# Phase 2 reworked: residual tile double-buffered, second halves of the gate and output projections moved onto the z PSUM pair, split and finish steps reordered across units

A Trainium2 kernel in raw Bass, reviewed for correctness before it was run.

## The reference

~~~python
import numpy as np
import jax
import jax.numpy as jnp
def _softmax(x, axis=-1):
    return jax.nn.softmax(x, axis=axis)
def _gelu(x):
    return jax.nn.gelu(x, approximate=True)
def _silu(x):
    return jax.nn.silu(x)
def _sigmoid(x):
    return jax.nn.sigmoid(x)
def _layernorm(x, axis=-1, eps=1e-05):
    m = jnp.mean(x, axis=axis, keepdims=True)
    v = jnp.var(x, axis=axis, keepdims=True)
    return (x - m) / jnp.sqrt(v + eps)
def _scatter_add(tgt, idx, src, axis=0):
    return tgt.at[idx].add(src)
def _segment_sum(src, seg, n):
    return jax.ops.segment_sum(src, seg, n)
kernel_name = 'mk_prb_d1_jaxref_r4_26b9dd'
def setup_inputs(seed: int=0):
    np.random.seed(seed)
    _w = jnp.asarray
    def _L0_attn_setup():
        import jax, jax.numpy as jnp
        import numpy as np
        B, N, D, H = (2, 512, 256, 16)
        DH = D // H
        EPS = 1e-05
        def _lrpe(t, theta, n):
            idx = jnp.arange(n, dtype=t.dtype).reshape(1, n, 1)
            th = theta * idx
            return jnp.concatenate([t * jnp.cos(th), t * jnp.sin(th)], axis=-1)
        key = jax.random.key(seed)
        ks = jax.random.split(key, 8)
        x = jax.random.normal(ks[0], (B, N, D), dtype=jnp.float32)
        context = jax.random.normal(ks[1], (B, N, D), dtype=jnp.float32)
        Wqkvu = jax.random.normal(ks[2], (4 * D, D), dtype=jnp.float32) * 0.02
        bqkvu = jax.random.normal(ks[3], (4 * D,), dtype=jnp.float32) * 0.02
        Wout = jax.random.normal(ks[4], (D, D), dtype=jnp.float32) * 0.02
        bout = jax.random.normal(ks[5], (D,), dtype=jnp.float32) * 0.02
        theta = (10000.0 ** (-2.0 / D * jnp.arange(D, dtype=jnp.float32))).reshape(H, 1, DH)
        ln_w = jnp.ones((D,), dtype=jnp.float32)
        ln_b = jnp.zeros((D,), dtype=jnp.float32)
        return {'x': x, 'context': context, 'Wqkvu': Wqkvu, 'bqkvu': bqkvu, 'Wout': Wout, 'bout': bout, 'theta': theta, 'ln_w': ln_w, 'ln_b': ln_b}
    _L0_attn_in = _L0_attn_setup()
    def _L0_ffn_setup():
        import jax, jax.numpy as jnp
        import numpy as np
        DIM = 256
        def _reference_tuple_inner(x, W_r, W_k, W_v, mu_r, mu_k):
            B, T, C = x.shape
            x_prev = jnp.concatenate([jnp.zeros((B, 1, C), x.dtype), x[:, :-1, :]], axis=1)
            xr = mu_r * x + (1.0 - mu_r) * x_prev
            xk = mu_k * x + (1.0 - mu_k) * x_prev
            r = jax.nn.sigmoid(jnp.einsum('btc,dc->btd', xr, W_r))
            k = jnp.einsum('btc,dc->btd', xk, W_k)
            k_act = jnp.square(jax.nn.relu(k))
            out = r * jnp.einsum('btc,dc->btd', k_act, W_v)
            new_state = x[:, -1, :]
            return (out, new_state)
        key = jax.random.key(seed)
        ks = jax.random.split(key, 6)
        B, T, C = (8, 512, DIM)
        x = jax.random.normal(ks[0], (B, T, C), dtype=jnp.float32)
        s = 1.0 / np.sqrt(C)
        W_r = jax.random.uniform(ks[1], (C, C), jnp.float32, -s, s)
        W_k = jax.random.uniform(ks[2], (C, C), jnp.float32, -s, s)
        W_v = jax.random.uniform(ks[3], (C, C), jnp.float32, -s, s)
        mu_r = jax.random.uniform(ks[4], (C,), jnp.float32)
        mu_k = jax.random.uniform(ks[5], (C,), jnp.float32)
        return {'x': x, 'W_r': W_r, 'W_k': W_k, 'W_v': W_v, 'mu_r': mu_r, 'mu_k': mu_k}
    _L0_ffn_in = _L0_ffn_setup()
    _d = {'L0_attn_x': _L0_attn_in['x'], 'L0_attn_context': _L0_attn_in['context'], 'L0_attn_Wqkvu': _L0_attn_in['Wqkvu'], 'L0_attn_bqkvu': _L0_attn_in['bqkvu'], 'L0_attn_Wout': _L0_attn_in['Wout'], 'L0_attn_bout': _L0_attn_in['bout'], 'L0_attn_theta': _L0_attn_in['theta'], 'L0_attn_ln_w': _L0_attn_in['ln_w'], 'L0_attn_ln_b': _L0_attn_in['ln_b'], 'L0_ffn_W_r': _L0_ffn_in['W_r'], 'L0_ffn_W_k': _L0_ffn_in['W_k'], 'L0_ffn_W_v': _L0_ffn_in['W_v'], 'L0_ffn_mu_r': _L0_ffn_in['mu_r'], 'L0_ffn_mu_k': _L0_ffn_in['mu_k']}
    _x0 = _d['L0_attn_x']
    _d['L0_attn_x'] = jax.random.normal(jax.random.fold_in(jax.random.key(seed), 1), (2, 2048, 256), dtype=_x0.dtype)
    del _x0
    return _d
def reference(L0_attn_x, L0_attn_context, L0_attn_Wqkvu, L0_attn_bqkvu, L0_attn_Wout, L0_attn_bout, L0_attn_theta, L0_attn_ln_w, L0_attn_ln_b, L0_ffn_W_r, L0_ffn_W_k, L0_ffn_W_v, L0_ffn_mu_r, L0_ffn_mu_k):
    def _L0_attn_ref(x, context, Wqkvu, bqkvu, Wout, bout, theta, ln_w, ln_b):
        import jax, jax.numpy as jnp
        import numpy as np
        B, N, D, H = (2, 512, 256, 16)
        DH = D // H
        EPS = 1e-05
        def _lrpe(t, theta, n):
            idx = jnp.arange(n, dtype=t.dtype).reshape(1, n, 1)
            th = theta * idx
            return jnp.concatenate([t * jnp.cos(th), t * jnp.sin(th)], axis=-1)
        b, n, d = x.shape
        qkvu = x @ Wqkvu.T + bqkvu
        q, k, v, u = jnp.split(qkvu, 4, axis=-1)
        tohead = lambda t: t.reshape(b, n, H, DH).transpose(0, 2, 1, 3)
        q, k, v = (tohead(q), tohead(k), tohead(v))
        q = jax.nn.silu(q)
        k = jax.nn.silu(k)
        q = _lrpe(q, theta, n)
        k = _lrpe(k, theta, n)
        qk = jnp.einsum('bhmd,bhnd->bhmn', q, k)
        out = jnp.einsum('bhmn,bhne->bhme', qk, v)
        out = out.transpose(0, 2, 1, 3).reshape(b, n, d)
        mu = jnp.mean(out, axis=-1, keepdims=True)
        var = jnp.var(out, axis=-1, keepdims=True)
        out = (out - mu) * jax.lax.rsqrt(var + EPS) * ln_w + ln_b
        out = u * out
        return out @ Wout.T + bout
    def _L0_ffn_ref(x, W_r, W_k, W_v, mu_r, mu_k):
        import jax, jax.numpy as jnp
        import numpy as np
        DIM = 256
        def _reference_tuple_inner(x, W_r, W_k, W_v, mu_r, mu_k):
            B, T, C = x.shape
            x_prev = jnp.concatenate([jnp.zeros((B, 1, C), x.dtype), x[:, :-1, :]], axis=1)
            xr = mu_r * x + (1.0 - mu_r) * x_prev
            xk = mu_k * x + (1.0 - mu_k) * x_prev
            r = jax.nn.sigmoid(jnp.einsum('btc,dc->btd', xr, W_r))
            k = jnp.einsum('btc,dc->btd', xk, W_k)
            k_act = jnp.square(jax.nn.relu(k))
            out = r * jnp.einsum('btc,dc->btd', k_act, W_v)
            new_state = x[:, -1, :]
            return (out, new_state)
        return _reference_tuple_inner(x, W_r, W_k, W_v, mu_r, mu_k)[0]
    x = L0_attn_x
    xn = _layernorm(x, axis=-1)
    x = x + _L0_attn_ref(xn, L0_attn_context, L0_attn_Wqkvu, L0_attn_bqkvu, L0_attn_Wout, L0_attn_bout, L0_attn_theta, L0_attn_ln_w, L0_attn_ln_b) + _L0_ffn_ref(xn, L0_ffn_W_r, L0_ffn_W_k, L0_ffn_W_v, L0_ffn_mu_r, L0_ffn_mu_k)
    return x
_drawn_inputs = setup_inputs
def setup_inputs(seed=0):
    import zlib
    import numpy as np
    out = dict(_drawn_inputs(seed))
    spreads = {'L0_attn_ln_w': (1.0, 0.6), 'L0_attn_ln_b': (0.0, 0.754)}
    factors = {'L0_attn_bqkvu': 2.781, 'L0_attn_bout': 2.728, 'L0_ffn_W_r': 3.186, 'L0_ffn_mu_r': 6.408}
    for name, (base, spread) in spreads.items():
        noise = np.random.default_rng([zlib.crc32(name.encode()), seed]).standard_normal(out[name].shape)
        drawn = base * np.exp(spread * noise) if base else spread * noise
        out[name] = jnp.asarray(drawn.astype(out[name].dtype))
    for name, factor in factors.items():
        out[name] = (out[name] * factor).astype(out[name].dtype)
    return out
~~~

## The kernel before

This version passed the check below.

Parts that the change does not touch are left out, as marked.

~~~python
from contextlib import ExitStack
import concourse.bass as bass
import numpy as np
from concourse import mybir
F32 = mybir.dt.float32
F32R = mybir.dt.float32r
U32 = mybir.dt.uint32
ALU = mybir.AluOpType
ACT = mybir.ActivationFunctionType
P = 128
EPS = 1e-5
TWO_PI_HI = 6.28125
TWO_PI_LO = float(np.float32(2 * np.pi - 6.28125))
INV_TWO_PI = float(np.float32(1 / (2 * np.pi)))
ROUND = float(1.5 * 2**23)
PI_BELOW = 3.1415925
def lrpe_block_kernel(nc, x, w_qkvu_t, b_qkvu, w_out_t, b_out, theta, ln_w, ln_b,
                      w_r_t, w_k_t, w_v_t, mu_r, mu_k, consts, out):
    B, N, D = x.shape
    C = D // P
    BLK = 512
    T = BLK // P
    NP = N // BLK
    NT = N // P
    G = 64
    SMALL_LOADS = 8
# ... lines 27 to 29 left out
    with ExitStack() as ctx:
        def sb(name, shape, dt=F32, stack=None):
            return (stack or ctx).enter_context(nc.sbuf_tensor(name, shape, dt))
        def sem(name):
            return ctx.enter_context(nc.semaphore(name))
# ... lines 35 to 73 left out
        b_raw = q_t[0:1, 0, 0, 0:D]
        two = ExitStack()
        kv_bd = sb("kv_bd", [P, B, 2, C, P], stack=two)
        q_rot = sb("q_rot", [P, 2, C, BLK], stack=two)
        diff = sb("diff", [P, C, BLK], stack=two)
        x_mix = sb("x_mix", [P, C, BLK], stack=two)
        xk_hi = sb("xk_hi", [P, C, BLK], F32R, stack=two)
        xk_lo = sb("xk_lo", [P, C, BLK], F32R, stack=two)
        xr_hi = sb("xr_hi", [P, C, BLK], F32R, stack=two)
        xr_lo = sb("xr_lo", [P, C, BLK], F32R, stack=two)
        k_relu = sb("k_relu", [P, BLK], stack=two)
        k_sq = sb("k_sq", [P, BLK], stack=two)
        ka_hi = sb("ka_hi", [P, C, BLK], F32R, stack=two)
        ka_lo = sb("ka_lo", [P, C, BLK], F32R, stack=two)
        z = sb("z", [P, T, D], stack=two)
        z_aff = sb("z_aff", [P, C, BLK], stack=two)
        u_in = sb("u_in", [P, C, BLK], stack=two)
        gated = sb("gated", [P, C, BLK], stack=two)
        g_hi = sb("g_hi", [P, C, BLK], F32R, stack=two)
        g_lo = sb("g_lo", [P, C, BLK], F32R, stack=two)
        r_tanh = sb("r_tanh", [P, T, D], stack=two)
        y = sb("y", [P, B, T, D], stack=two)
        x_res = sb("x_res", [P, T, D], stack=two)
        b_out_bc = sb("b_out_bc", [P, D], stack=two)
        two.close()
        u_dram = nc.dram_tensor("u_dram", [B, C, P, N], F32, kind="Internal").ap()
        bank = [ctx.enter_context(nc.psum_tensor(f"bank{i}", [P, BLK], F32)) for i in range(4)]
        pair_a = ctx.enter_context(nc.psum_tensor("pair_a", [P, 2, BLK], F32))
        pair_b = ctx.enter_context(nc.psum_tensor("pair_b", [P, 2, BLK], F32))
        k_ps, v_ps, rot_ps, kv_ps = bank
        xn_ps, qu_ps = pair_a, pair_b
        r_ps, kf_ps, vf_ps, w_ps = bank
        o_ps, z_ps = pair_a, pair_b
        x_loaded = [sem(f"x_loaded{b}") for b in range(B)]
        w_loaded = [sem("w_kv_loaded"), sem("w_qu_loaded")]
        consts_loaded = sem("consts_loaded")
        small_loaded = sem("small_loaded")
        mix_loaded = sem("mix_loaded")
        bout_loaded = sem("bout_loaded")
        zeroed = sem("zeroed")
        w_hi_ready, w_lo_ready = sem("w_hi_ready"), sem("w_lo_ready")
        dve_step = sem("dve_step")
        pool_step = sem("pool_step")
# ... lines 117 to 130 left out
        k_rot_ready = sem("k_rot_ready")
        kv_done, kv_added = sem("kv_done"), sem("kv_added")
        rot_ready = sem("rot_ready")
        rot_transposed, rot_t_ready = sem("rot_transposed"), sem("rot_t_ready")
        kv_bd_zeroed = sem("kv_bd_zeroed")
        kv_turned, kv_bd_ready = sem("kv_turned"), sem("kv_bd_ready")
        diff_ready = sem("diff_ready")
        xk_raw_ready, xk_split = sem("xk_raw_ready"), sem("xk_split")
# ... lines 139 to 143 left out
        z_transposed = sem("z_transposed")
        aff_ready, gated_ready = sem("aff_ready"), sem("gated_ready")
        kf_done, relu_done, k_sq_ready = sem("kf_done"), sem("relu_done"), sem("k_sq_ready")
        ka_hi_ready, ka_lo_ready = sem("ka_hi_ready"), sem("ka_lo_ready")
        g_hi_ready, g_lo_ready = sem("g_hi_ready"), sem("g_lo_ready")
        u_loaded = sem("u_loaded")
        r_done, tanh_ready = sem("r_done"), sem("tanh_ready")
        vf_done, rv_ready = sem("vf_done"), sem("rv_ready")
        w_done, y_ready = sem("w_done"), sem("y_ready")
        res_loaded = sem("res_loaded")
        xb_ready, y_part = sem("xb_ready"), sem("y_part")
        stored = [sem(f"stored{b}") for b in range(B)]
        block = ctx.enter_context(nc.Block())
        def turns(eng, body):
            body(0, False)
            with eng.Fori(1, NP - 1) as p:
                body(p, False)
            body(NP - 1, True)
        def wait_for(eng, semaphore, count):
            if not (isinstance(count, int) and count <= 0):
                eng.wait_ge(semaphore, count)
        def unit(p, b):
            return 2 * p + b
        def next_unit(p, b):
            return (p, 1) if b == 0 else (p + 1, 0)
        def unit_before(p, b):
            return (p, 0) if b == 1 else (p - 1, 1)
        def has_before(p, b):
            return not (isinstance(p, int) and p == 0 and b == 0)
        def tokens(p, shift=0):
            return bass.ds(p * BLK + shift, BLK)
        @block.sync
        def _(sp):
            sp.dma_start(x_in[:, 0], x_v[0, 0]).then_inc(x_loaded[0], 16)
            w_v = w_qkvu_t.rearrange("(c p) n -> p c n", p=P)
            sp.dma_start(w_raw[:, :, 0:2 * D], w_v[:, :, 0:2 * D]).then_inc(w_loaded[0], 16)
            sp.dma_start(x_in[:, 1], x_v[1, 0]).then_inc(x_loaded[1], 16)
            sp.dma_start(w_raw[:, :, 2 * D:], w_v[:, :, 2 * D:]).then_inc(w_loaded[1], 16)
            sp.wait_ge(w_hi_ready, 2)
            sp.wait_ge(w_lo_ready, 2)
            for i, w in enumerate((w_r_t, w_k_t, w_v_t, w_out_t)):
                sp.dma_start(mix_raw[:, i], w.rearrange("(c p) n -> p c n", p=P)).then_inc(mix_loaded, 16)
            def phase1(p, last):
                for b in range(B):
                    u = unit(p, b)
                    if not last:
                        sp.wait_ge(xn_transposed, u + 1)
                        sp.dma_start(x_in[:, b], x_v[b, bass.ds(p + 1, 1)].rearrange("o i t c -> i (o t) c")
                                     ).then_inc(x_loaded[b], 16)
                    sp.wait_ge(u_ready, 2 * u + 2)
                    sp.dma_start(u_dram[b, :, :, tokens(p)].rearrange("c p n -> p c n"), u_out[:, b]
                                 ).then_inc(u_spilled[b], 16)
            turns(sp, phase1)
            for b in range(B):
                sp.wait_ge(u_spilled[b], 16 * NP)
            sp.wait_ge(kv_added, B * NP)
            sp.dma_start(b_out_bc[:], b_out.to_broadcast([P, D])).then_inc(bout_loaded, 16)
            def store(p, b, u):
                sp.wait_ge(y_ready, 2 * u + 2)
                sp.dma_start(out_v[b, bass.ds(p, 1)].rearrange("o i t c -> i (o t) c"), y[:, b]
                             ).then_inc(stored[b], 16)
            def phase2(p, last):
                for b in range(B):
                    u = unit(p, b)
                    wait_for(sp, y_part, 2 * u)
                    sp.dma_start(x_res[:], x_v[b, bass.ds(p, 1)].rearrange("o i t c -> i (o t) c")
                                 ).then_inc(res_loaded, 16)
                    wait_for(sp, gated_ready, 2 * u)
                    sp.dma_start(u_in[:], u_dram[b, :, :, tokens(p)].rearrange("c p n -> p c n")
                                 ).then_inc(u_loaded, 16)
                    if has_before(p, b):
                        store(*unit_before(p, b), u - 1)
            turns(sp, phase2)
            store(NP - 1, B - 1, B * NP - 1)
            for b in range(B):
                sp.wait_ge(stored[b], 16 * NP)
        @block.gpsimd
        def _(pool):
            nc.gpsimd.memset(neg_half[:], -0.5).then_inc(pool_step, 1)
            nc.gpsimd.memset(kv_acc[:], 0.0).then_inc(zeroed, 1)
            nc.gpsimd.memset(xn_t[:, :, :, 0:1], 0.0).then_inc(zeroed, 1)
            nc.gpsimd.memset(neg_one[:], -1.0).then_inc(pool_step, 1)
            nc.gpsimd.memset(eps[:], EPS).then_inc(pool_step, 1)
            pool.wait_ge(pool_step, 3)
            def rstd_of(b, ready, base):
                nc.gpsimd.tensor_tensor(rstd[:, b], mv[:, b, :, 1], eps[:], ALU.add).then_inc(pool_step, 1)
                nc.gpsimd.tensor_tensor(nmr[:, b], mv[:, b, :, 0], neg_one[:], ALU.mult).then_inc(pool_step, 1)
                pool.wait_ge(pool_step, base + 2)
                nc.gpsimd.tensor_tensor(rstd[:, b], rstd[:, b], neg_half[:], ALU.pow).then_inc(pool_step, 1)
                pool.wait_ge(pool_step, base + 3)
                nc.gpsimd.tensor_tensor(nmr[:, b], nmr[:, b], rstd[:, b], ALU.mult).then_inc(ready, 1)
            def phase1(p, last):
                for b in range(B):
                    u = unit(p, b)
                    pool.wait_ge(mv_ready, u + 1)
                    rstd_of(b, rstd_ready, 3 + 3 * u)
                    if isinstance(p, int) and p == 0:
                        half = slice(b * 2 * D, (b + 1) * 2 * D)
                        pool.wait_ge(w_hi_ready, b + 1)
                        nc.gpsimd.tensor_tensor(w_lo[:, :, half], w_raw[:, :, half], w_hi[:, :, half].bitcast(F32),
                                                ALU.subtract).then_inc(w_lo_ready, 1)
            turns(pool, phase1)
            pool.wait_ge(mix_hi_ready, 1)
            nc.gpsimd.tensor_tensor(mix_lo[:], mix_raw, mix_hi[:].bitcast(F32), ALU.subtract).then_inc(mix_lo_ready, 1)
            pool.wait_ge(rot_ready, 2 * NP)
            nc.gpsimd.memset(kv_bd[:], 0.0).then_inc(kv_bd_zeroed, 1)
            pool.wait_ge(mix_lo_ready, 1)
            pool.wait_ge(kv_added, B * NP)
            pool.wait_ge(xn_t_ready, B * NP)
            def make_diff(p, b, u):
                wait_for(pool, xr_raw_ready, u)
                nc.gpsimd.tensor_tensor(diff[:], xn_t[:, :, b, tokens(p, 1)], xn_t[:, :, b, tokens(p)],
                                        ALU.subtract).then_inc(diff_ready, 1)
            def xr_low(u):
                pool.wait_ge(xr_raw_ready, u + 1)
                pool.wait_ge(xr_split, 2 * u + 1)
                nc.gpsimd.tensor_tensor(xr_lo[:], x_mix[:], xr_hi[:].bitcast(F32), ALU.subtract).then_inc(xr_split, 1)
            make_diff(0, 0, 0)
            xr_low(0)
            pool.wait_ge(bout_loaded, 16)
            def phase2(p, last):
                for b in range(B):
                    u = unit(p, b)
                    end = last and b == 1
                    if not end:
                        make_diff(*next_unit(p, b), u + 1)
                    pool.wait_ge(res_loaded, 16 * (u + 1))
                    nc.gpsimd.tensor_tensor(x_res[:], x_res[:], b_out_bc[:].unsqueeze(1).to_broadcast([P, T, D]),
                                            ALU.add).then_inc(xb_ready, 1)
                    pool.wait_ge(mv2_ready, u + 1)
                    rstd_of(b, rstd2_ready, 3 + 3 * B * NP + 3 * u)
                    if not end:
                        xr_low(u + 1)
                    pool.wait_ge(xb_ready, u + 1)
                    for j in range(2):
                        pool.wait_ge(rv_ready, 2 * u + j + 1)
                        nc.gpsimd.tensor_tensor(y[:, b, 2 * j:2 * j + 2], y[:, b, 2 * j:2 * j + 2],
                                                x_res[:, 2 * j:2 * j + 2], ALU.add).then_inc(y_part, 1)
            turns(pool, phase2)
        @block.scalar
        def _(act):
            act.dma_start(const[:], consts).then_inc(consts_loaded, 16)
            act.dma_start(theta_bc[:], theta.to_broadcast([P, D])).then_inc(consts_loaded, 16)
            nc.scalar.preload_act_table_set("silu_and_others")
            act.dma_start(b_raw, b_qkvu[:, 0:D]).then_inc(small_loaded, 16)
            act.dma_start(b_v_bc[:], b_qkvu[:, D:2 * D].to_broadcast([P, D])).then_inc(small_loaded, 16)
            col = lambda a: a.rearrange("o (c p) -> p (o c)", p=P)
            with nc.allow_non_contiguous_dma(reason="six columns of a few hundred bytes"):
                for dst, src in ((bq, col(b_qkvu[:, 2 * D:3 * D])), (bu, col(b_qkvu[:, 3 * D:4 * D])),
                                 (lnw, col(ln_w)), (lnb, col(ln_b)), (mur, col(mu_r)), (muk, col(mu_k))):
                    act.dma_start(dst, src).then_inc(small_loaded, 16)
            def keep_xn_t(p, b, u):
                act.wait_ge(xn_transposed, u + 1)
                nc.scalar.activation(xn_t[:, :, b, tokens(p, 1)], xn_ps[:], ACT.Copy).then_inc(xn_t_ready, 1)
            def sin_cos(n):
                act.wait_ge(angle_step, 7 * (n + 1))
                nc.scalar.activation(rot[:, 1], angle[:, 0], ACT.Sin).then_inc(rot_ready, 1)
                nc.scalar.activation(rot[:, 0], angle[:, 1], ACT.Sin, bias=half_pi[:], scale=-1.0).then_inc(rot_ready, 1)
            def keep_rot_t(p, j, count):
                act.wait_ge(rot_transposed, count + 1)
                nc.scalar.activation(rot_t[:, j // C, j % C, tokens(p)], rot_ps[:], ACT.Copy).then_inc(rot_t_ready, 1)
            for i in range(2):
                act.wait_ge(w_loaded[i], 16)
                half = slice(i * 2 * D, (i + 1) * 2 * D)
                nc.scalar.activation(w_hi[:, :, half], w_raw[:, :, half], ACT.Copy).then_inc(w_hi_ready, 1)
                if i == 0:
                    act.wait_ge(zeroed, 4)
# ... lines 311 to 313 left out
            def phase1(p, last):
                for b in range(B):
# ... lines 316 to 336 left out
                    keep_rot_t(p, 2 * b + 1, 4 * p + 2 * b + 1)
                    if last and b == 0:
                        act.wait_ge(mix_loaded, 16 * 4)
                        nc.scalar.activation(mix_raw[:, 2], mix_raw[:, 2], ACT.Copy, scale=0.5).then_inc(mix_halved, 1)
                        act.wait_ge(mix_halved, 1)
                        nc.scalar.activation(mix_hi[:], mix_raw, ACT.Copy).then_inc(mix_hi_ready, 1)
                if not last:
                    act.wait_ge(k_rot_ready, 2 * unit(p, 1) + 2)
                    sin_cos(p + 1)
            turns(act, phase1)
            def split_xr(u):
                act.wait_ge(xr_raw_ready, u + 1)
                wait_for(act, r_done, 2 * u)
                nc.scalar.activation(xr_hi[:], x_mix[:], ACT.Copy).then_inc(xr_split, 1)
            def split_xk(u):
                act.wait_ge(xk_raw_ready, u + 1)
                wait_for(act, kf_done, 2 * u)
                nc.scalar.activation(xk_hi[:], x_mix[:], ACT.Copy).then_inc(xk_split, 1)
            def gate(u, j):
                act.wait_ge(r_done, 2 * u + j + 1)
                wait_for(act, rv_ready, 2 * u)
                nc.scalar.activation(r_tanh[:, 2 * j:2 * j + 2], r_ps[:].rearrange("p (t n) -> p t n", t=2),
                                     ACT.Tanh, scale=0.5).then_inc(tanh_ready, 1)
            def phase2(p, last):
                for b in range(B):
                    u = unit(p, b)
                    end = last and b == 1
                    for c in range(C):
                        act.wait_ge(kf_done, 2 * u + c + 1)
                        wait_for(act, ka_hi_ready, 2 * u + c)
                        nc.scalar.activation(k_relu[:], kf_ps[:], ACT.Relu).then_inc(relu_done, 1)
                        act.wait_ge(relu_done, 2 * u + c + 1)
                        wait_for(act, ka_lo_ready, 2 * u + c)
                        nc.scalar.activation(k_sq[:], k_relu[:], ACT.Square).then_inc(k_sq_ready, 1)
                        wait_for(act, vf_done, 2 * u)
                        nc.scalar.activation(ka_hi[:, c], k_relu[:], ACT.Square).then_inc(ka_hi_ready, 1)
                    gate(u, 0)
                    if not end:
                        split_xk(u + 1)
                    act.wait_ge(rstd2_ready, u + 1)
                    wait_for(act, z_transposed, u)
                    for t in range(T):
                        ins = nc.scalar.activation(z[:, t], o_ps[:, t // 2, (t % 2) * D:(t % 2 + 1) * D], ACT.Identity,
                                                   bias=nmr[:, b, t:t + 1], scale=rstd[:, b, t:t + 1])
                    ins.then_inc(z_ready, 1)
                    gate(u, 1)
                    for c in range(C):
                        act.wait_ge(z_transposed, u + 1)
                        wait_for(act, gated_ready, 2 * u)
                        nc.scalar.activation(z_aff[:, c], z_ps[:, c], ACT.Identity, bias=lnb[:, c:c + 1],
                                             scale=lnw[:, c:c + 1]).then_inc(aff_ready, 1)
                    if not end:
                        split_xr(u + 1)
                    for c in range(C):
                        act.wait_ge(gated_ready, 2 * u + c + 1)
                        wait_for(act, w_done, 2 * u)
                        nc.scalar.activation(g_hi[:, c], gated[:, c], ACT.Copy).then_inc(g_hi_ready, 1)
            act.wait_ge(kv_added, B * NP)
            split_xk(0)
            split_xr(0)
            turns(act, phase2)
        @block.vector
        def _(dve):
            count = [0]
            def then(ins):
                count[0] += 1
                ins.then_inc(dve_step, 1)
                dve.wait_ge(dve_step, count[0])
            nc.vector.memset(half_pi[:], float(np.float32(np.pi / 2))).then_inc(zeroed, 1)
            nc.vector.memset(ones_r[:].bitcast(F32), 1.0).then_inc(zeroed, 1)
            then(nc.vector.memset(b_row[:].bitcast(F32), 0.0))
# ... lines 408 to 416 left out
            def norm1(b, u):
                dve.wait_ge(rstd_ready, u + 1)
                for t in range(T):
                    ins = nc.vector.tensor_scalar(x_in[:, b, t], x_in[:, b, t], mv[:, b, t, 0:1], rstd[:, b, t:t + 1],
                                                  ALU.subtract, ALU.mult)
                ins.then_inc(xn_ready, 1)
            def split(p, b, u):
# ... lines 424 to 427 left out
                nc.vector.tensor_tensor(xn_lo[:, b], xn_t[:, :, b, tokens(p, 1)], xn_hi[:, b].bitcast(F32),
                                        ALU.subtract).then_inc(split_ready, 1)
            ANGLE_STEPS = 7
            def angles(n, first, end):
                a, k = angle[:, 0], angle[:, 1]
                steps = (
# ... lines 434 to 458 left out
            def add_kv(b, u):
                dve.wait_ge(kv_done, u + 1)
                nc.vector.tensor_tensor(kv_acc[:, b], kv_acc[:, b],
                                        kv_ps[:, 0:C * 2 * G].rearrange("p (c s g) -> p c s g", c=C, s=2),
                                        ALU.add).then_inc(kv_added, 1)
            def add_bias_v(u, j):
                dve.wait_ge(v_proj, 2 * u + j + 1)
                wait_for(dve, kv_done, u)
                nc.vector.tensor_tensor(v_sb[:, 2 * j:2 * j + 2], v_ps[:].rearrange("p (t n) -> p t n", t=2),
                                        b_v_bc[:].unsqueeze(1).to_broadcast([P, 2, D]), ALU.add).then_inc(v_ready, 1)
            dve.wait_ge(consts_loaded, 32)
            angles(0, 0, 3)
# ... lines 471 to 475 left out
            then(nc.vector.tensor_copy(b_row[0:1], b_raw))
            nc.vector.tensor_tensor(b_row[32:33], b_raw, b_row[0:1].bitcast(F32), ALU.subtract).then_inc(b_row_ready, 1)
            dve.wait_ge(zeroed, 4)
            split(0, 0, 0)
# ... lines 480 to 504 left out
            for b in range(B):
                dve.wait_ge(kv_turned, b + 1)
                turned = bank[b][:, 0:C * P].rearrange("p (c e) -> p c e", c=C)
                for cs in range(2):
# ... lines 509 to 512 left out
                ins.then_inc(kv_bd_ready, 1)
            def rotate_q(p, b, u, *parts):
                wait_for(dve, o_done, 2 * u)
                for cs in parts:
                    nc.vector.tensor_tensor(q_rot[:, cs], q_t[:, :, b, tokens(p)], rot_t[:, cs, :, tokens(p)],
                                            ALU.mult).then_inc(q_rot_ready, 1)
            def mixed(mu, p, b, u, ready):
                dve.wait_ge(diff_ready, u + 1)
                for c in range(C):
                    ins = nc.vector.scalar_tensor_tensor(x_mix[:, c], diff[:, c], mu[:, c:c + 1],
                                                         xn_t[:, c, b, tokens(p)], ALU.mult, ALU.add)
                ins.then_inc(ready, 1)
            def xk_raw(p, b, u):
                wait_for(dve, xr_split, 2 * u)
                mixed(muk, p, b, u, xk_raw_ready)
            def xk_low(u):
                dve.wait_ge(xk_split, 2 * u + 1)
                nc.vector.tensor_tensor(xk_lo[:], x_mix[:], xk_hi[:].bitcast(F32), ALU.subtract).then_inc(xk_split, 1)
            def xr_raw(p, b, u):
                dve.wait_ge(xk_split, 2 * u + 2)
                mixed(mur, p, b, u, xr_raw_ready)
            def ka_low(u, c):
                dve.wait_ge(k_sq_ready, 2 * u + c + 1)
                dve.wait_ge(ka_hi_ready, 2 * u + c + 1)
                nc.vector.tensor_tensor(ka_lo[:, c], k_sq[:], ka_hi[:, c].bitcast(F32), ALU.subtract
                                        ).then_inc(ka_lo_ready, 1)
            def finish(p, b, u, j):
                dve.wait_ge(w_done, 2 * u + j + 1)
                dve.wait_ge(y_part, 2 * u + j + 1)
                nc.vector.tensor_tensor(y[:, b, 2 * j:2 * j + 2], w_ps[:].rearrange("p (t n) -> p t n", t=2),
                                        y[:, b, 2 * j:2 * j + 2], ALU.add).then_inc(y_ready, 1)
            dve.wait_ge(q_ready, 2 * B * NP)
            dve.wait_ge(u_ready, 2 * B * NP)
            dve.wait_ge(rot_t_ready, 4 * NP)
            xk_raw(0, 0, 0)
            rotate_q(0, 0, 0, 0, 1)
            xk_low(0)
            xr_raw(0, 0, 0)
            def phase2(p, last):
                for b in range(B):
                    u = unit(p, b)
                    end = last and b == 1
                    def gate_v(j):
                        dve.wait_ge(vf_done, 2 * u + j + 1)
                        dve.wait_ge(tanh_ready, 2 * u + j + 1)
                        if j == 0:
                            wait_for(dve, stored[b], 16 * p)
                        nc.vector.scalar_tensor_tensor(y[:, b, 2 * j:2 * j + 2], r_tanh[:, 2 * j:2 * j + 2], 1.0,
                                                       vf_ps[:].rearrange("p (t n) -> p t n", t=2),
                                                       ALU.add, ALU.mult).then_inc(rv_ready, 1)
                    for j in range(2):
                        ka_low(u, j)
                        dve.wait_ge(o_done, 2 * u + j + 1)
                        for i in range(2):
                            nc.vector.bn_stats(stats[:, 2 * j + i], o_ps[:, j, i * D:(i + 1) * D]).then_inc(stats_ready, 1)
                    dve.wait_ge(stats_ready, T * (B * NP + u + 1))
                    nc.vector.memset(tick[:], 0.0)
                    for t in range(T):
                        ins = nc.vector.bn_aggr(mv[:, b, t], stats[:, t])
                    ins.then_inc(mv2_ready, 1)
                    if not end:
                        xk_raw(*next_unit(p, b), u + 1)
                    for j in range(2):
                        if has_before(p, b):
                            finish(*unit_before(p, b), u - 1, j)
                        if not end:
                            rotate_q(*next_unit(p, b), u + 1, j)
                    gate_v(0)
                    if not end:
                        xk_low(u + 1)
                        xr_raw(*next_unit(p, b), u + 1)
                    for c in range(C):
                        dve.wait_ge(aff_ready, 2 * u + c + 1)
                        if c == 0:
                            dve.wait_ge(u_loaded, 16 * (u + 1))
                            wait_for(dve, g_hi_ready, 2 * u)
                        nc.vector.tensor_tensor(gated[:, c], z_aff[:, c], u_in[:, c], ALU.mult).then_inc(gated_ready, 1)
                    gate_v(1)
                    dve.wait_ge(g_hi_ready, 2 * u + 2)
                    nc.vector.tensor_tensor(g_lo[:], gated[:], g_hi[:].bitcast(F32), ALU.subtract).then_inc(g_lo_ready, 1)
            turns(dve, phase2)
            for j in range(2):
                finish(NP - 1, B - 1, B * NP - 1, j)
        @block.tensor
        def _(pe):
            K0, V0, Q0, U0 = 0, D, 2 * D, 3 * D
            def turn_xn(b, u):
                pe.wait_ge(xn_ready, u + 1)
                wait_for(pe, xn_t_ready, u)
                for c in range(C):
                    for t in range(T):
                        ins = nc.tensor.transpose(xn_ps[:, c, t * P:(t + 1) * P], x_in[:, b, t, c * P:(c + 1) * P], ident)
                ins.then_inc(xn_transposed, 1)
            def tile_pair(ps, b, j, w0, bias):
                if bias:
                    nc.tensor.matmul(ps[:], ones_r[:], b_row[:].unsqueeze(1).to_broadcast([P, 2, D]),
                                     start=True, stop=False)
                for i in range(2):
                    t = 2 * j + i
                    for c in range(C):
                        for x_part, w_part in ((xn_hi, w_hi), (xn_hi, w_lo), (xn_lo, w_hi)):
                            ins = nc.tensor.matmul(ps[:, i * D:(i + 1) * D], x_part[:, b, c, t * P:(t + 1) * P],
                                                   w_part[:, c, w0:w0 + D],
                                                   start=not bias and c == 0 and x_part is xn_hi and w_part is w_hi,
                                                   stop=(i == 1 or not bias) and c == C - 1 and x_part is xn_lo)
                return ins
            def channels(ps, b, w0):
# ... lines 620 to 637 left out
            def phase1(p, last):
                for b in range(B):
# ... lines 640 to 661 left out
                    pe.wait_ge(k_rot_ready, 2 * u + 2)
                    wait_for(pe, kv_added, u)
                    for t in range(T):
                        for c in range(C):
                            for h in range(2):
                                d0 = c * P + h * G
                                ins = nc.tensor.matmul(
                                    kv_ps[h * G:(h + 1) * G, c * 2 * G:(c + 1) * 2 * G],
                                    v_sb[:, t, d0:d0 + G], k_rot[:, t, :, d0:d0 + G],
                                    start=t == 0 and c == 0, stop=t == T - 1, skip_group_check=True)
                    ins.then_inc(kv_done, 1)
            turns(pe, phase1)
            for b in range(B):
                pe.wait_ge(kv_added, B * NP)
                for c in range(C):
                    ins = nc.tensor.transpose(bank[b][:, c * P:(c + 1) * P],
                                              kv_acc[:, b, c].rearrange("p s g -> p (s g)"), ident)
                ins.then_inc(kv_turned, 1)
            W_R, W_K, W_V, W_O = range(4)
            def rows(ps, x_hi, x_lo, w, j):
                for i in range(2):
                    t = 2 * j + i
                    for c in range(C):
                        for x_part, w_part in ((x_hi, mix_hi), (x_hi, mix_lo), (x_lo, mix_hi)):
                            ins = nc.tensor.matmul(ps[:, i * D:(i + 1) * D], x_part[:, c, t * P:(t + 1) * P],
                                                   w_part[:, w, c],
                                                   start=c == 0 and x_part is x_hi and w_part is mix_hi,
                                                   stop=c == C - 1 and x_part is x_lo)
                return ins
            pe.wait_ge(mix_hi_ready, 1)
            pe.wait_ge(mix_lo_ready, 1)
            def project(u, j):
                pe.wait_ge(g_hi_ready, 2 * u + 2)
                pe.wait_ge(g_lo_ready, u + 1)
                wait_for(pe, y_ready, 2 * u + j)
                rows(w_ps, g_hi, g_lo, W_O, j).then_inc(w_done, 1)
            def phase2(p, last):
                for b in range(B):
                    u = unit(p, b)
                    def attend(j):
                        for i in range(2):
                            t = 2 * j + i
                            for c in range(C):
                                for cs in range(2):
                                    ins = nc.tensor.matmul(o_ps[:, j, i * D + c * P:i * D + (c + 1) * P],
# ... lines 707 to 709 left out
                    def mix_k(o):
                        wait_for(pe, relu_done, 2 * u + o)
                        for c in range(C):
                            for w_part, x_part in ((mix_hi, xk_hi), (mix_lo, xk_hi), (mix_hi, xk_lo)):
                                ins = nc.tensor.matmul(kf_ps[:], w_part[:, W_K, c, o * P:(o + 1) * P], x_part[:, c],
                                                       start=c == 0 and w_part is mix_hi and x_part is xk_hi,
                                                       stop=c == C - 1 and x_part is xk_lo)
                        ins.then_inc(kf_done, 1)
                    def mix_r(j):
                        wait_for(pe, tanh_ready, 2 * u + j)
                        rows(r_ps, xr_hi, xr_lo, W_R, j).then_inc(r_done, 1)
                    def mix_v(j):
                        wait_for(pe, rv_ready, 2 * u + j)
                        rows(vf_ps, ka_hi, ka_lo, W_V, j).then_inc(vf_done, 1)
                    pe.wait_ge(xk_split, 2 * u + 2)
                    mix_k(0)
                    if isinstance(p, int) and p == 0 and b == 0:
                        pe.wait_ge(kv_bd_ready, B)
                    pe.wait_ge(q_rot_ready, 2 * u + 2)
                    wait_for(pe, z_ready, u)
                    attend(0)
                    mix_k(1)
                    attend(1)
                    if has_before(p, b):
                        project(u - 1, 0)
                    pe.wait_ge(xr_split, 2 * u + 2)
                    mix_r(0)
                    if has_before(p, b):
                        project(u - 1, 1)
                    mix_r(1)
                    pe.wait_ge(ka_hi_ready, 2 * u + 2)
                    pe.wait_ge(ka_lo_ready, 2 * u + 2)
                    mix_v(0)
                    pe.wait_ge(z_ready, u + 1)
                    wait_for(pe, aff_ready, 2 * u)
                    for c in range(C):
                        for t in range(T):
                            ins = nc.tensor.transpose(z_ps[:, c, t * P:(t + 1) * P], z[:, t, c * P:(c + 1) * P], ident)
                    ins.then_inc(z_transposed, 1)
                    mix_v(1)
            turns(pe, phase2)
            for j in range(2):
                project(B * NP - 1, j)
def kernel(L0_attn_x, L0_attn_context, L0_attn_Wqkvu, L0_attn_bqkvu, L0_attn_Wout, L0_attn_bout, L0_attn_theta,
           L0_attn_ln_w, L0_attn_ln_b, L0_ffn_W_r, L0_ffn_W_k, L0_ffn_W_v, L0_ffn_mu_r, L0_ffn_mu_k):
    import concourse.bacc as bacc
# ... lines 756 to 784 left out
    args = [nc.dram_tensor(n, a.shape, mybir.dt.from_np(a.dtype), kind="ExternalInput").ap() for n, a in arrays.items()]
    out = nc.dram_tensor("out", x.shape, mybir.dt.from_np(x.dtype), kind="ExternalOutput").ap()
# ... lines 787 to 790 left out
~~~

## The change

The change loosens the phase 2 pipeline. `r_ps` and `w_ps` each get a second bank by borrowing the two banks of `z_ps` while they are idle. The residual tile `x_res` gets one slot per batch with its own load semaphore. The hi/lo split of `gated` moves into the next unit on ScalarE and VectorE, and the second residual add moves into the next unit on GpSimd, so that no engine waits for them at the end of a unit.

~~~diff
--- before.py
+++ after.py
@@ -92,19 +92,21 @@
         g_hi = sb("g_hi", [P, C, BLK], F32R, stack=two)
         g_lo = sb("g_lo", [P, C, BLK], F32R, stack=two)
         r_tanh = sb("r_tanh", [P, T, D], stack=two)
         y = sb("y", [P, B, T, D], stack=two)
-        x_res = sb("x_res", [P, T, D], stack=two)
+        x_res = sb("x_res", [P, B, T, D], stack=two)
         b_out_bc = sb("b_out_bc", [P, D], stack=two)
         two.close()
         u_dram = nc.dram_tensor("u_dram", [B, C, P, N], F32, kind="Internal").ap()
         bank = [ctx.enter_context(nc.psum_tensor(f"bank{i}", [P, BLK], F32)) for i in range(4)]
         pair_a = ctx.enter_context(nc.psum_tensor("pair_a", [P, 2, BLK], F32))
         pair_b = ctx.enter_context(nc.psum_tensor("pair_b", [P, 2, BLK], F32))
         k_ps, v_ps, rot_ps, kv_ps = bank
         xn_ps, qu_ps = pair_a, pair_b
-        r_ps, kf_ps, vf_ps, w_ps = bank
         o_ps, z_ps = pair_a, pair_b
+        kf_ps, vf_ps = bank[0:2]
+        r_ps = bank[2], z_ps[:, 0]
+        w_ps = bank[3], z_ps[:, 1]
         x_loaded = [sem(f"x_loaded{b}") for b in range(B)]
         w_loaded = [sem("w_kv_loaded"), sem("w_qu_loaded")]
         consts_loaded = sem("consts_loaded")
         small_loaded = sem("small_loaded")
@@ -149,9 +151,9 @@
         u_loaded = sem("u_loaded")
         r_done, tanh_ready = sem("r_done"), sem("tanh_ready")
         vf_done, rv_ready = sem("vf_done"), sem("rv_ready")
         w_done, y_ready = sem("w_done"), sem("y_ready")
-        res_loaded = sem("res_loaded")
+        res_loaded = [sem(f"res_loaded{b}") for b in range(B)]
         xb_ready, y_part = sem("xb_ready"), sem("y_part")
         stored = [sem(f"stored{b}") for b in range(B)]
         block = ctx.enter_context(nc.Block())
         def turns(eng, body):
@@ -195,20 +197,20 @@
                                  ).then_inc(u_spilled[b], 16)
             turns(sp, phase1)
             for b in range(B):
                 sp.wait_ge(u_spilled[b], 16 * NP)
-            sp.wait_ge(kv_added, B * NP)
+            sp.wait_ge(kv_turned, B)
             sp.dma_start(b_out_bc[:], b_out.to_broadcast([P, D])).then_inc(bout_loaded, 16)
             def store(p, b, u):
                 sp.wait_ge(y_ready, 2 * u + 2)
                 sp.dma_start(out_v[b, bass.ds(p, 1)].rearrange("o i t c -> i (o t) c"), y[:, b]
                              ).then_inc(stored[b], 16)
             def phase2(p, last):
                 for b in range(B):
                     u = unit(p, b)
-                    wait_for(sp, y_part, 2 * u)
-                    sp.dma_start(x_res[:], x_v[b, bass.ds(p, 1)].rearrange("o i t c -> i (o t) c")
-                                 ).then_inc(res_loaded, 16)
+                    wait_for(sp, y_part, 2 * (u - 1))
+                    sp.dma_start(x_res[:, b], x_v[b, bass.ds(p, 1)].rearrange("o i t c -> i (o t) c")
+                                 ).then_inc(res_loaded[b], 16)
                     wait_for(sp, gated_ready, 2 * u)
                     sp.dma_start(u_in[:], u_dram[b, :, :, tokens(p)].rearrange("c p n -> p c n")
                                  ).then_inc(u_loaded, 16)
                     if has_before(p, b):
@@ -260,27 +262,31 @@
                 nc.gpsimd.tensor_tensor(xr_lo[:], x_mix[:], xr_hi[:].bitcast(F32), ALU.subtract).then_inc(xr_split, 1)
             make_diff(0, 0, 0)
             xr_low(0)
             pool.wait_ge(bout_loaded, 16)
+            def add_residual(b, u, j):
+                pool.wait_ge(xb_ready, u + 1)
+                pool.wait_ge(rv_ready, 2 * u + j + 1)
+                nc.gpsimd.tensor_tensor(y[:, b, 2 * j:2 * j + 2], y[:, b, 2 * j:2 * j + 2],
+                                        x_res[:, b, 2 * j:2 * j + 2], ALU.add).then_inc(y_part, 1)
             def phase2(p, last):
                 for b in range(B):
                     u = unit(p, b)
                     end = last and b == 1
                     if not end:
                         make_diff(*next_unit(p, b), u + 1)
-                    pool.wait_ge(res_loaded, 16 * (u + 1))
-                    nc.gpsimd.tensor_tensor(x_res[:], x_res[:], b_out_bc[:].unsqueeze(1).to_broadcast([P, T, D]),
-                                            ALU.add).then_inc(xb_ready, 1)
+                    if has_before(p, b):
+                        add_residual(1 - b, u - 1, 1)
                     pool.wait_ge(mv2_ready, u + 1)
                     rstd_of(b, rstd2_ready, 3 + 3 * B * NP + 3 * u)
+                    pool.wait_ge(res_loaded[b], 16 * (p + 1))
+                    nc.gpsimd.tensor_tensor(x_res[:, b], x_res[:, b], b_out_bc[:].unsqueeze(1).to_broadcast([P, T, D]),
+                                            ALU.add).then_inc(xb_ready, 1)
+                    add_residual(b, u, 0)
                     if not end:
                         xr_low(u + 1)
-                    pool.wait_ge(xb_ready, u + 1)
-                    for j in range(2):
-                        pool.wait_ge(rv_ready, 2 * u + j + 1)
-                        nc.gpsimd.tensor_tensor(y[:, b, 2 * j:2 * j + 2], y[:, b, 2 * j:2 * j + 2],
-                                                x_res[:, 2 * j:2 * j + 2], ALU.add).then_inc(y_part, 1)
             turns(pool, phase2)
+            add_residual(B - 1, B * NP - 1, 1)
         @block.scalar
         def _(act):
             act.dma_start(const[:], consts).then_inc(consts_loaded, 16)
             act.dma_start(theta_bc[:], theta.to_broadcast([P, D])).then_inc(consts_loaded, 16)
@@ -354,10 +360,15 @@
                 nc.scalar.activation(xk_hi[:], x_mix[:], ACT.Copy).then_inc(xk_split, 1)
             def gate(u, j):
                 act.wait_ge(r_done, 2 * u + j + 1)
                 wait_for(act, rv_ready, 2 * u)
-                nc.scalar.activation(r_tanh[:, 2 * j:2 * j + 2], r_ps[:].rearrange("p (t n) -> p t n", t=2),
+                nc.scalar.activation(r_tanh[:, 2 * j:2 * j + 2], r_ps[j][:].rearrange("p (t n) -> p t n", t=2),
                                      ACT.Tanh, scale=0.5).then_inc(tanh_ready, 1)
+            def split_gated(u):
+                for c in range(C):
+                    act.wait_ge(gated_ready, 2 * u + c + 1)
+                    wait_for(act, w_done, 2 * u)
+                    nc.scalar.activation(g_hi[:, c], gated[:, c], ACT.Copy).then_inc(g_hi_ready, 1)
             def phase2(p, last):
                 for b in range(B):
                     u = unit(p, b)
                     end = last and b == 1
@@ -369,8 +380,10 @@
                         wait_for(act, ka_lo_ready, 2 * u + c)
                         nc.scalar.activation(k_sq[:], k_relu[:], ACT.Square).then_inc(k_sq_ready, 1)
                         wait_for(act, vf_done, 2 * u)
                         nc.scalar.activation(ka_hi[:, c], k_relu[:], ACT.Square).then_inc(ka_hi_ready, 1)
+                        if c == 0 and has_before(p, b):
+                            split_gated(u - 1)
                     gate(u, 0)
                     if not end:
                         split_xk(u + 1)
                     act.wait_ge(rstd2_ready, u + 1)
@@ -386,16 +399,13 @@
                         nc.scalar.activation(z_aff[:, c], z_ps[:, c], ACT.Identity, bias=lnb[:, c:c + 1],
                                              scale=lnw[:, c:c + 1]).then_inc(aff_ready, 1)
                     if not end:
                         split_xr(u + 1)
-                    for c in range(C):
-                        act.wait_ge(gated_ready, 2 * u + c + 1)
-                        wait_for(act, w_done, 2 * u)
-                        nc.scalar.activation(g_hi[:, c], gated[:, c], ACT.Copy).then_inc(g_hi_ready, 1)
             act.wait_ge(kv_added, B * NP)
             split_xk(0)
             split_xr(0)
             turns(act, phase2)
+            split_gated(B * NP - 1)
         @block.vector
         def _(dve):
             count = [0]
             def then(ins):
@@ -535,12 +545,15 @@
                 dve.wait_ge(k_sq_ready, 2 * u + c + 1)
                 dve.wait_ge(ka_hi_ready, 2 * u + c + 1)
                 nc.vector.tensor_tensor(ka_lo[:, c], k_sq[:], ka_hi[:, c].bitcast(F32), ALU.subtract
                                         ).then_inc(ka_lo_ready, 1)
+            def gated_low(u):
+                dve.wait_ge(g_hi_ready, 2 * u + 2)
+                nc.vector.tensor_tensor(g_lo[:], gated[:], g_hi[:].bitcast(F32), ALU.subtract).then_inc(g_lo_ready, 1)
             def finish(p, b, u, j):
                 dve.wait_ge(w_done, 2 * u + j + 1)
                 dve.wait_ge(y_part, 2 * u + j + 1)
-                nc.vector.tensor_tensor(y[:, b, 2 * j:2 * j + 2], w_ps[:].rearrange("p (t n) -> p t n", t=2),
+                nc.vector.tensor_tensor(y[:, b, 2 * j:2 * j + 2], w_ps[j][:].rearrange("p (t n) -> p t n", t=2),
                                         y[:, b, 2 * j:2 * j + 2], ALU.add).then_inc(y_ready, 1)
             dve.wait_ge(q_ready, 2 * B * NP)
             dve.wait_ge(u_ready, 2 * B * NP)
             dve.wait_ge(rot_t_ready, 4 * NP)
@@ -564,34 +577,38 @@
                         ka_low(u, j)
                         dve.wait_ge(o_done, 2 * u + j + 1)
                         for i in range(2):
                             nc.vector.bn_stats(stats[:, 2 * j + i], o_ps[:, j, i * D:(i + 1) * D]).then_inc(stats_ready, 1)
+                        if j == 0 and has_before(p, b):
+                            gated_low(u - 1)
                     dve.wait_ge(stats_ready, T * (B * NP + u + 1))
                     nc.vector.memset(tick[:], 0.0)
                     for t in range(T):
                         ins = nc.vector.bn_aggr(mv[:, b, t], stats[:, t])
                     ins.then_inc(mv2_ready, 1)
                     if not end:
                         xk_raw(*next_unit(p, b), u + 1)
-                    for j in range(2):
-                        if has_before(p, b):
-                            finish(*unit_before(p, b), u - 1, j)
-                        if not end:
-                            rotate_q(*next_unit(p, b), u + 1, j)
+                        rotate_q(*next_unit(p, b), u + 1, 0)
+                    if has_before(p, b):
+                        finish(*unit_before(p, b), u - 1, 0)
+                    if not end:
+                        xk_low(u + 1)
+                    if has_before(p, b):
+                        finish(*unit_before(p, b), u - 1, 1)
+                    if not end:
+                        rotate_q(*next_unit(p, b), u + 1, 1)
                     gate_v(0)
                     if not end:
-                        xk_low(u + 1)
                         xr_raw(*next_unit(p, b), u + 1)
                     for c in range(C):
                         dve.wait_ge(aff_ready, 2 * u + c + 1)
                         if c == 0:
                             dve.wait_ge(u_loaded, 16 * (u + 1))
-                            wait_for(dve, g_hi_ready, 2 * u)
+                            wait_for(dve, g_lo_ready, u)
                         nc.vector.tensor_tensor(gated[:, c], z_aff[:, c], u_in[:, c], ALU.mult).then_inc(gated_ready, 1)
                     gate_v(1)
-                    dve.wait_ge(g_hi_ready, 2 * u + 2)
-                    nc.vector.tensor_tensor(g_lo[:], gated[:], g_hi[:].bitcast(F32), ALU.subtract).then_inc(g_lo_ready, 1)
             turns(dve, phase2)
+            gated_low(B * NP - 1)
             for j in range(2):
                 finish(NP - 1, B - 1, B * NP - 1, j)
         @block.tensor
         def _(pe):
@@ -692,10 +709,10 @@
             pe.wait_ge(mix_lo_ready, 1)
             def project(u, j):
                 pe.wait_ge(g_hi_ready, 2 * u + 2)
                 pe.wait_ge(g_lo_ready, u + 1)
-                wait_for(pe, y_ready, 2 * u + j)
-                rows(w_ps, g_hi, g_lo, W_O, j).then_inc(w_done, 1)
+                wait_for(pe, y_ready, 2 * u)
+                rows(w_ps[j], g_hi, g_lo, W_O, j).then_inc(w_done, 1)
             def phase2(p, last):
                 for b in range(B):
                     u = unit(p, b)
                     def attend(j):
@@ -715,10 +732,12 @@
                                                        start=c == 0 and w_part is mix_hi and x_part is xk_hi,
                                                        stop=c == C - 1 and x_part is xk_lo)
                         ins.then_inc(kf_done, 1)
                     def mix_r(j):
-                        wait_for(pe, tanh_ready, 2 * u + j)
-                        rows(r_ps, xr_hi, xr_lo, W_R, j).then_inc(r_done, 1)
+                        wait_for(pe, tanh_ready, 2 * u)
+                        if j == 1:
+                            wait_for(pe, aff_ready, 2 * u)
+                        rows(r_ps[j], xr_hi, xr_lo, W_R, j).then_inc(r_done, 1)
                     def mix_v(j):
                         wait_for(pe, rv_ready, 2 * u + j)
                         rows(vf_ps, ka_hi, ka_lo, W_V, j).then_inc(vf_done, 1)
                     pe.wait_ge(xk_split, 2 * u + 2)
@@ -729,21 +748,22 @@
                     wait_for(pe, z_ready, u)
                     attend(0)
                     mix_k(1)
                     attend(1)
-                    if has_before(p, b):
-                        project(u - 1, 0)
                     pe.wait_ge(xr_split, 2 * u + 2)
-                    mix_r(0)
-                    if has_before(p, b):
-                        project(u - 1, 1)
-                    mix_r(1)
+                    for j in range(2):
+                        mix_r(j)
+                        if has_before(p, b):
+                            project(u - 1, j)
                     pe.wait_ge(ka_hi_ready, 2 * u + 2)
                     pe.wait_ge(ka_lo_ready, 2 * u + 2)
                     mix_v(0)
                     pe.wait_ge(z_ready, u + 1)
-                    wait_for(pe, aff_ready, 2 * u)
-                    for c in range(C):
+                    for c in range(C):
+                        if c == 0:
+                            pe.wait_ge(tanh_ready, 2 * u + 2)
+                        else:
+                            wait_for(pe, y_ready, 2 * u)
                         for t in range(T):
                             ins = nc.tensor.transpose(z_ps[:, c, t * P:(t + 1) * P], z[:, t, c * P:(c + 1) * P], ident)
                     ins.then_inc(z_transposed, 1)
                     mix_v(1)
~~~

## The check

The check is the build for the chip, then a run in the instruction-level simulator with its race detector on. The run must end, and the outputs must be finite and agree with the reference within bounds. The ways it can end:

A. it passes
B. a data race: two accesses to the same memory (SBUF, PSUM or DRAM) that nothing orders, a PSUM bank conflict among them
C. a semaphore race: a wait that different increments can meet, or an increment or clear that is not ordered with a wait and can change what the wait sees
D. deadlock or hang: instructions wait on each other for ever, whether the build finds the cycle, the simulator stops, or the run times out
E. NaN or inf turns up in an output or on the way
F. wrong values: finite, but they differ from the reference by more than the check allows
G. a read of memory that was never written or still holds another tile's data, or an access out of bounds
H. the build refuses the kernel: no space, an operand or instruction that the hardware rules do not allow, or a check of the builder such as low-precision accumulation
I. the chip stops the program with an error

## The review, before the run

Here u = 2p + b, NP = 4, and there are 8 units.

**Borrowed z banks, the riskiest part.**
- `r_ps[1]` is `z_ps[:, 0]`. `mix_r(1)` of unit u waits `tanh_ready` 2u and `aff_ready` 2u, so both `z_aff` reads of u-1 are finished.
- ScalarE reads it in `gate(u, 1)`. The c = 0 transposes wait `tanh_ready` 2u+2, which is exactly that gate.
- `w_ps[1]` is `z_ps[:, 1]`. `project(u-1, 1)` follows `mix_r(1)` in PE order, so it inherits `aff_ready` 2u. It also waits `y_ready` 2(u-1).
- The c = 1 transposes wait `y_ready` 2u, which is `finish(u-1, 1)`.
- The final `project(7, 1)` is outside the loop. `g_hi_ready` 16 implies `gated_ready` 16, which implies `aff_ready` 16. Safe.
- The halves of `pair_b` are 2 KiB each, so simultaneous users are in different banks.

**Single banks after renaming.**
- `kf_ps` is now bank 0, and `mix_k(0)` at u = 0 runs before `pe.wait_ge(kv_bd_ready, B)`. PE has already waited `xk_split` 2. Its second increment is `xk_low(0)`, which follows the `turned` copies on VectorE. The old version relied on the same chain for bank 1.
- Bank 2 (`rot_ps`, now `r_ps[0]`) and `pair_b` (`qu_ps`) are first rewritten after `xk_split` 2. VectorE had waited `rot_t_ready`, `q_ready` and `u_ready` in full before `xk_raw(0)`.
- `w_ps[0]` waits `y_ready` 2(u-1), so `finish(u-2, 0)` has read it.

**x_res.**
- Slot b at unit u was last read by unit u-2, whose second add brings `y_part` to 2(u-1). SP waits exactly that. The value is -2 or 0 at p = 0 and is skipped.
- `y_part` increments in the order (u-1, 1), (u, 0), (u, 1), all from GpSimd, so `finish` sees the right add.
- With two loads in flight at p = 0, `res_loaded[b]` is one semaphore per slot, and 16(p+1) is correct.

**gated, g_hi, g_lo.**
- `gated(u)` waits `g_lo_ready` u. `gated_low(u-1)` waits `g_hi_ready` 2u, so both readers are finished.
- `g_hi(u-1)` waits `w_done` 2(u-1), so `project(u-2)` is finished; `g_lo` inherits this.
- The trailing `split_gated`, `gated_low` and `add_residual` complete all counts: `g_hi_ready` 16, `g_lo_ready` 8, `y_part` 16.

**Deadlock.**
- In PE unit u, `project(u-1, 0)` needs `split_gated(u-1)`, which needs only `kf_done` 2u+1 and older work. It also needs `gated_low(u-1)`, which needs `attend(0)`. Both precede it on PE.
- The c = 0 transposes need `gate(u, 1)`, which needs `mix_r(1)` and z. z needs `rstd2_ready`, and GpSimd reaches that after `rv_ready` 2u from unit u-1.
- The c = 1 transposes need `finish(u-1, 1)`: `w_done` 2u, `y_part` 2u, and `xk_low(u+1)` before it. `xk_low(u+1)` needs `split_xk(u+1)`, which ScalarE issues before z.
- `rotate_q(u+1, 1)` after `finish` is needed only by PE unit u+1. `add_residual(b, u, 0)` needs `mix_v(0)`, which does not depend on the following `xr_low`. No cycle.

**Two-engine semaphores.** On `xk_split` and `xr_split`, the second increment always waits for the first, and the next unit's first waits for both. No ambiguity.

**SBUF layout, the place of least trust.** `x_res` grows by 4 KiB per partition, from a phase 2 stack of about 91136 bytes to 95232. `x_res[:, 1]` and `b_out_bc` move onto other phase 1 bytes, whose allocation is not shown. They are first written by SP, which now waits `kv_turned` B. That covers PE's `kv_acc` reads and, through `kv_added`, the compute chain before them. The GpSimd read of `mix_raw` is outside that chain, and the deliberate wait suggests `kv_acc` is the neighbour. Persistent tiles of about 115 KB plus this stack stay just under the roughly 208 KiB the Trainium skill's SBUF page calls usable.

**Shapes and numerics.** `r_ps[j]` and `w_ps[j]` are [128, 512] in both forms. Each accumulation group stays in one bank with its own start. The arithmetic is unchanged.

A 0.80, B 0.08, C 0.01, D 0.04, E 0.01, F 0.02, G 0.01, H 0.02, I 0.01

Forecast: A

## The result

The version passed the check.

## An earlier try

An earlier version of this change failed with a semaphore race:

~~~text
SemaphoreRace: Pool (I-308) waits for semaphore $171 res_loaded >= 16, which can be met by SP (I-125) (incremented it to 16) and also by SP (I-127) (incremented it to 32): on hardware the wait may pass after either.
~~~

From that version to this one:

~~~diff
--- before.py
+++ after.py
@@ -146,19 +146,19 @@
         z_transposed = sem("z_transposed")
         aff_ready, gated_ready = sem("aff_ready"), sem("gated_ready")
         kf_done, relu_done, k_sq_ready = sem("kf_done"), sem("relu_done"), sem("k_sq_ready")
         ka_hi_ready, ka_lo_ready = sem("ka_hi_ready"), sem("ka_lo_ready")
         g_hi_ready, g_lo_ready = sem("g_hi_ready"), sem("g_lo_ready")
         u_loaded = sem("u_loaded")
         r_done, tanh_ready = sem("r_done"), sem("tanh_ready")
         vf_done, rv_ready = sem("vf_done"), sem("rv_ready")
         w_done, y_ready = sem("w_done"), sem("y_ready")
-        res_loaded = sem("res_loaded")
+        res_loaded = [sem(f"res_loaded{b}") for b in range(B)]
         xb_ready, y_part = sem("xb_ready"), sem("y_part")
         stored = [sem(f"stored{b}") for b in range(B)]
         block = ctx.enter_context(nc.Block())
         def turns(eng, body):
             body(0, False)
             with eng.Fori(1, NP - 1) as p:
                 body(p, False)
             body(NP - 1, True)
         def wait_for(eng, semaphore, count):
@@ -203,19 +203,19 @@
             def store(p, b, u):
                 sp.wait_ge(y_ready, 2 * u + 2)
                 sp.dma_start(out_v[b, bass.ds(p, 1)].rearrange("o i t c -> i (o t) c"), y[:, b]
                              ).then_inc(stored[b], 16)
             def phase2(p, last):
                 for b in range(B):
                     u = unit(p, b)
                     wait_for(sp, y_part, 2 * (u - 1))
                     sp.dma_start(x_res[:, b], x_v[b, bass.ds(p, 1)].rearrange("o i t c -> i (o t) c")
-                                 ).then_inc(res_loaded, 16)
+                                 ).then_inc(res_loaded[b], 16)
                     wait_for(sp, gated_ready, 2 * u)
                     sp.dma_start(u_in[:], u_dram[b, :, :, tokens(p)].rearrange("c p n -> p c n")
                                  ).then_inc(u_loaded, 16)
                     if has_before(p, b):
                         store(*unit_before(p, b), u - 1)
             turns(sp, phase2)
             store(NP - 1, B - 1, B * NP - 1)
             for b in range(B):
                 sp.wait_ge(stored[b], 16 * NP)
@@ -272,19 +272,19 @@
                 for b in range(B):
                     u = unit(p, b)
                     end = last and b == 1
                     if not end:
                         make_diff(*next_unit(p, b), u + 1)
                     if has_before(p, b):
                         add_residual(1 - b, u - 1, 1)
                     pool.wait_ge(mv2_ready, u + 1)
                     rstd_of(b, rstd2_ready, 3 + 3 * B * NP + 3 * u)
-                    pool.wait_ge(res_loaded, 16 * (u + 1))
+                    pool.wait_ge(res_loaded[b], 16 * (p + 1))
                     nc.gpsimd.tensor_tensor(x_res[:, b], x_res[:, b], b_out_bc[:].unsqueeze(1).to_broadcast([P, T, D]),
                                             ALU.add).then_inc(xb_ready, 1)
                     add_residual(b, u, 0)
                     if not end:
                         xr_low(u + 1)
             turns(pool, phase2)
             add_residual(B - 1, B * NP - 1, 1)
         @block.scalar
         def _(act):
~~~

## Why

The version passed, and the earlier try differs from it only in `res_loaded`, so that semaphore is the one place settled by two runs.

**Residual loads.** `wait_for(sp, y_part, 2 * (u - 1))` lets SP load unit u while unit u-1 still uses the other slot. At p = 0 both counts (-2 and 0) are skipped. SP therefore issues the x_res load of unit 0, the u_in load and the x_res load of unit 1 with no wait between them.

With one semaphore, the first x_res load raises it to 16 and the second to 32. GpSimd's `>= 16` for unit 0 could be met by either, which is what the message says. The Trainium skill's DMA page gives the danger on the chip: engines of the later transfer can fill the count before the earlier one has fully landed.

Now `res_loaded[b]` counts one slot. The next load into slot b waits for `y_part` 2(u-1), which is the second add of unit u-2. GpSimd reaches that add only after its own `pool.wait_ge(res_loaded[b], 16 * (p + 1))` for that unit. At most one load per semaphore is in flight.

**Borrowed bank `z_ps[:, 0]`.** PE writes it in `mix_r(1)`, ScalarE reads it in `gate(u, 1)`, then PE overwrites it with the c = 0 transposes. The order comes from `pe.wait_ge(tanh_ready, 2 * u + 2)`. The nearby `z_ready` wait would not do, because ScalarE issues the z activations before `gate(u, 1)`. Without the tanh wait, the transposes could overwrite r while ScalarE reads it (not run). In the other direction, `wait_for(pe, aff_ready, 2 * u)` keeps `mix_r(1)` behind the `z_aff` reads of unit u-1.

**Borrowed bank `z_ps[:, 1]`.** `project(u-1, 1)` writes it, `finish` reads it, and the c = 1 transposes wait for `y_ready` 2u, which is the second finish of unit u-1.

That wait also carries the deadlock risk. On VectorE, the second `finish` stands before the `gated` loop. Were it placed after that loop, VectorE would first wait for `aff_ready` of unit u. ScalarE would wait for `z_transposed`, and PE for the `y_ready` that VectorE had not yet reached (not run).

**gated, g_hi, g_lo.** Both halves of the split now run in the next unit. `gated_low(u - 1)` waits for `g_hi_ready` 2u, and the next write of `gated` waits for `g_lo_ready` u. The trailing `split_gated(B * NP - 1)`, `gated_low(B * NP - 1)` and `add_residual(B - 1, B * NP - 1, 1)` bring the counts to 16, 8 and 16. Without one of them, the last `project` or `finish` would wait for ever (not run).

**SBUF reuse.** The phase 2 tiles before `x_res` take 86016 bytes per partition, and `x_res[:, 0]` takes the next 4096. `x_res[:, 1]` then covers 90112 to 94208 and `b_out_bc` 94208 to 95232. The run shows that the build found space and that no race was reported there.

**Not settled.** The declarations that would show what lies under those bytes are left out. Whether `sp.wait_ge(kv_turned, B)` was needed in place of the `kv_added` wait is also open, since both tries contain it. No run removes the bank waits one at a time.

## On a chip

The Trainium skill's PSUM page says that two engines in one bank and quadrant at once raise a collision error and can return wrong data, so the borrowed halves of `pair_b` depend on the same waits on the chip. The simulator's race detector reported none; no chip run, and so no timing gain, is shown.

## The review in hindsight

The forecast was right. The deciding steps were the bank hand-overs worked out with counts ("The c = 0 transposes wait `tanh_ready` 2u+2, which is exactly that gate") and the line on the two residual loads in flight. That line names the property whose absence failed the earlier try.

Two points are weaker. "With two loads in flight at p = 0" is too narrow. In later units the load for u+1 waits for `y_part` 2u and, through the u_in load and the store before it on SP, for `gated_ready` 2u and `y_ready` 2u. None of these requires unit u's load to have landed, so the overlap can recur throughout the loop. The separate semaphores cover that too.

The figure "about 115 KB" for the persistent tiles cannot be derived from the printed lines, and the margin it leaves is thin. The build's acceptance supports the conclusion that the tiles fit, not that number.

## What to carry to other kernels

When a loaded tile gains a second slot, check whether loads to both slots can be in flight together; if so, give each slot its own semaphore and count per slot. The earlier try shows the detector refusing a single shared one, and the DMA page asks for one semaphore per in-flight slot. When a PSUM bank is lent to a second user, write down every hand-over in both directions and find the wait that names the last reader.
